# A change to a kernel

A Trainium2 kernel in Tile. Each change is traced through the code before it is run; then its result is given, and at the end why.

## The inputs

The reference program's inputs, by name, type and shape:

~~~text
x: float32 [2, 64, 64, 128]
L0_conv_w_qkv: float32 [128, 384]
L0_conv_pos_emb_h: float32 [127, 32]
L0_conv_pos_emb_w: float32 [127, 32]
L1_conv_norm_a: float32 [128]
L1_conv_norm_b: float32 [128]
L1_conv_Wl: float32 [128, 128]
L1_conv_bl: float32 [128]
L1_conv_Wr: float32 [128, 128]
L1_conv_br: float32 [128]
L1_conv_Wlg: float32 [128, 128]
L1_conv_blg: float32 [128]
L1_conv_Wrg: float32 [128, 128]
L1_conv_brg: float32 [128]
L1_conv_Wog: float32 [128, 128]
L1_conv_bog: float32 [128]
L1_conv_on_a: float32 [128]
L1_conv_on_b: float32 [128]
L1_conv_Wo: float32 [128, 128]
L1_conv_bo: float32 [128]
L2_attn_Wq: float32 [128, 128]
L2_attn_bq: float32 [128]
L2_attn_Wk: float32 [128, 128]
L2_attn_bk: float32 [128]
L2_attn_Wv: float32 [128, 128]
L2_attn_bv: float32 [128]
L2_attn_Wu: float32 [128, 256]
L2_attn_bu: float32 [256]
L2_attn_pos_w: float32 [4095]
L2_attn_ln_gamma: float32 [256]
L2_attn_ln_beta: float32 [256]
L2_attn_Wf: float32 [256, 128]
L2_attn_bf: float32 [128]
L2_ffn_gate_w: float32 [64, 128]
L2_ffn_gate_b: float32 [64]
L2_ffn_weight1: float32 [64, 129, 512]
L2_ffn_weight2: float32 [64, 513, 128]
L3_attn_Wq: float32 [128, 128]
L3_attn_bq: float32 [128]
L3_attn_Wk: float32 [128, 128]
L3_attn_bk: float32 [128]
L3_attn_Wv: float32 [128, 128]
L3_attn_bv: float32 [128]
L3_ffn_router_w: float32 [128, 8]
L3_ffn_router_b: float32 [8]
L3_ffn_expert_w: float32 [8, 128, 128]
L3_ffn_expert_b: float32 [8, 128]
~~~

## The kernel

This version passes the check below. Parts that the changes do not touch are left out, as marked.

~~~python
from contextlib import ExitStack
import concourse.bass as bass
import concourse.tile as tile
from concourse import mybir
from concourse.masks import make_identity, make_upper_triangular
from concourse._compat import with_exitstack
F32 = mybir.dt.float32
AF = mybir.ActivationFunctionType
ALU = mybir.AluOpType
AX = mybir.AxisListType
PSUM = bass.MemoryType.PSUM
P = 128
B = 2
S = 64
L = S * S
NC = L // P
C = 128
NH = 4
HD = C // NH
GROUP = 4
E1 = 64
FF = 512
E2 = 8
AHEAD = 3 * P
def row_bcast(v: bass.AP, n: int) -> bass.AP:
    return bass.AP(tensor=v.tensor, offset=v.offset, ap=[[0, P], [1, n]])
def column(v: bass.AP) -> bass.AP:
    return v.rearrange("(p o) -> p o", o=1)
class Net:
    def __init__(self, ctx, tc, ins, out):
        self.tc, self.nc = tc, tc.nc
        self.ins, self.out = ins, out
        nc = self.nc
        self.const = ctx.enter_context(tc.tile_pool(reuse_waits="tile", name="const", bufs=1))
        self.small = ctx.enter_context(tc.tile_pool(reuse_waits="tile", name="small", bufs=4))
        self.x = self.const.tile([P, B * NC, C], F32, tag="x", name="x")
        src = ins["x"].rearrange("b h w c -> (b h w) c").rearrange("(g p) c -> p g c", p=P)
        for g in range(0, B * NC, 8):
            nc.sync.dma_start(out=self.x[:, g : g + 8, :], in_=src[:, g : g + 8, :])
# ... lines 40 to 53 left out
    def load(self, pool, name, shape, src):
        t = pool.tile(shape, F32, tag=name, name=name)
        self.nc.sync.dma_start(out=t, in_=src)
        return t
    def load_T(self, pool, ps, name, src, rows, cols):
        nc = self.nc
        raw = self.small.tile([P, P], F32, tag="rawT", name=f"{name}_raw", bufs=2)
        nc.sync.dma_start(out=raw[:rows, :cols], in_=src)
        pt = ps.tile([P, 512], F32, tag="misc", name=f"{name}_ps")
        nc.tensor.transpose(pt[:cols, :rows], raw[:rows, :cols], self.ident[:rows, :rows])
# ... lines 64 to 74 stand in the diff
        nc.vector.reciprocal(r, s)
        q = pool.tile([P, n], F32, tag=f"rs_q{n}", name="rs_q")
        nc.vector.tensor_tensor(q, r, r, ALU.mult)
        nc.vector.tensor_tensor(q, q, v, ALU.mult)
        nc.vector.tensor_scalar(q, q, -0.5, 1.5, ALU.mult, ALU.add)
        nc.vector.tensor_tensor(out, r, q, ALU.mult)
    def group_block(self, ps, st, b, g, xT=None):
        nc = self.nc
        pt = ps.tile([P, 512], F32, tag="misc", name=f"gt{b}_{g}")
# ... lines 84 to 87 left out
        nc.vector.bn_stats(st[:, g, :], pt)
        if xT is not None:
            nc.scalar.copy(xT[:, g * 512 : (g + 1) * 512], pt)
    def group_stats(self, ps, st, b):
        nc = self.nc
        mv = self.small.tile([P, 2], F32, tag="gmv", name=f"gmv{b}")
        nc.vector.bn_aggr(mv, st)
        pm = ps.tile([P, 512], F32, tag="misc", name=f"gpm{b}")
        nc.tensor.matmul(pm[:, 0:1], lhsT=self.gmat, rhs=mv[:, 0:1], start=True, stop=True)
        gm = self.small.tile([P, 1], F32, tag="gm", name=f"gm{b}")
        nc.vector.tensor_copy(gm, pm[:, 0:1])
        d = self.small.tile([P, 1], F32, tag="gd", name=f"gd{b}")
        nc.vector.tensor_tensor(d, mv[:, 0:1], gm, ALU.subtract)
        v = self.small.tile([P, 1], F32, tag="gv", name=f"gv{b}")
        nc.vector.scalar_tensor_tensor(v, d, d, mv[:, 1:2], ALU.mult, ALU.add)
        pv = ps.tile([P, 512], F32, tag="misc", name=f"gpv{b}")
        nc.tensor.matmul(pv[:, 0:1], lhsT=self.gmat, rhs=v, start=True, stop=True)
        gr = self.small.tile([P, 1], F32, tag="gr", name=f"gr{b}")
        self.rstd(gr, pv[:, 0:1], 1e-5, 1)
        return gm, gr
    def group_rows(self, ps, gb, stats):
        nc = self.nc
        pb = ps.tile([P, 512], F32, tag="misc", name="gpb")
        for i, t in enumerate(stats):
            nc.tensor.matmul(
                pb[:, i * C : (i + 1) * C],
                lhsT=t.broadcast_to([P, P]),
                rhs=self.ident,
                start=True,
                stop=True,
            )
        nc.vector.tensor_copy(gb, pb[:, : 2 * C])
    def group_norm(self, y, b, g, gb):
        nc = self.nc
        n0 = b * NC + 4 * g
        row = [gb[:, i * C : (i + 1) * C].unsqueeze(1).broadcast_to([P, 4, C]) for i in range(2)]
        nc.vector.tensor_tensor(y, self.x[:, n0 : n0 + 4, :], row[0], ALU.subtract)
        nc.vector.tensor_tensor(y, y, row[1], ALU.mult)
    def row_stats(self, mv, src, tag, bufs=4):
        nc = self.nc
        for i in range(src.shape[1]):
            s6 = self.small.tile([P, 6], F32, tag="lst", name=f"st{tag}_{i}")
            nc.vector.bn_stats(s6, src[:, i, :])
            nc.vector.bn_aggr(mv[:, i, :], s6)
    def normalize(self, out, src, mv, r, i):
        self.nc.vector.tensor_scalar(
            out, src, mv[:, i, 0:1], r[:, i : i + 1], ALU.subtract, ALU.mult
        )
# ... lines 136 to 178 left out
        for i, part in enumerate(parts):
            nc.vector.tensor_reduce(mx[:, i : i + 1], part, AX.X, ALU.max)
        pt = ps.tile([P, 512], F32, tag="misc", name=f"bpt_{tag}")
# ... lines 182 to 204 left out
    def layer0(self, xT, gst, na, nb):
        nc, tc, ins = self.nc, self.tc, self.ins
        with ExitStack() as st:
            wp = st.enter_context(tc.tile_pool(reuse_waits="tile", name="l0w", bufs=1))
# ... lines 209 to 211 left out
            with (
                tc.tile_pool(reuse_waits="tile", name="l0s", bufs=2) as ap,
# ... lines 214 to 221 left out
                    pt = ps.tile([P, 512], F32, tag="misc", name=f"l0pe{n}")
# ... lines 223 to 233 left out
                pg = ps.tile([P, 512], F32, tag="misc", name="l0gram")
# ... lines 235 to 248 left out
                pg = ps.tile([P, 512], F32, tag="misc", name="l0gg")
# ... lines 250 to 263 left out
                pt = ps.tile([P, 512], F32, tag="misc", name="l0traces")
# ... lines 265 to 300 left out
                        pn = ps.tile([P, 512], F32, tag="misc", name=f"l0n{b}_{half}")
# ... lines 302 to 325 left out
            with fits.Else():
                self.l0_any(xT, w, pe)
                with (
                    tc.tile_pool(reuse_waits="tile", name="l0e", bufs=1) as ap,
                    tc.tile_pool(reuse_waits="tile", name="l0ep", bufs=2, space=PSUM) as ps,
                ):
                    gb = ap.tile([P, 2 * C], F32, tag="gb", name="l0gb")
# ... lines 333 to 339 left out
        for _ in self.l1_rows(ps, xT, 0, st, gb):
# ... lines 341 to 344 left out
    def l1_rows(self, ps, xT, b, st, gb):
        nc = self.nc
        self.group_rows(ps, gb, self.group_stats(ps, st, b))
        yield
        y = xT.rearrange("p (n c) -> p n c", c=C)
        mv = self.small.tile([P, NC, 2], F32, tag="l2mv", name=f"l1mv{b}", bufs=2)
        for g in range(NC // 4):
            blk = slice(4 * g, 4 * g + 4)
            self.group_norm(y[:, blk, :], b, g, gb)
            yield
        for n in range(0, NC, 2):
            self.row_stats(mv[:, n : n + 2, :], y[:, n : n + 2, :], f"l1{b}_{n}")
            yield
        r = self.small.tile([P, NC], F32, tag="l2r", name=f"l1r{b}", bufs=2)
        self.rstd(r, mv[:, :, 1], 1e-5, NC)
        m = self.small.tile([P, NC], F32, tag="l1m", name=f"l1m{b}", bufs=1)
        nc.vector.scalar_tensor_tensor(m, mv[:, :, 0], -1.0, r, ALU.mult, ALU.mult)
        yield
        for n in range(NC):
            if n % 2:
                nc.scalar.activation(
                    y[:, n, :], y[:, n, :], AF.Identity, bias=m[:, n : n + 1], scale=r[:, n : n + 1]
                )
            else:
                self.normalize(y[:, n, :], y[:, n, :], mv, r, n)
            if n % 4 == 3:
                yield
    def l1_turn(self, ps, xT, b, g, na, nb):
        nc = self.nc
        blk = slice(g * 512, (g + 1) * 512)
        pt = ps.tile([P, 512], F32, tag="misc", name=f"l1pt{b}_{g}")
        for k in range(4):
            at = g * 512 + k * P
            nc.tensor.transpose(pt[:, k * P : (k + 1) * P], xT[:, at : at + P], self.ident)
        nc.scalar.activation(xT[:, blk], pt, AF.Identity, bias=nb, scale=na)
    def l0_values(self, ps, b, xT, w, v, ones=False):
        nc = self.nc
        for g in range(NC // 4):
            pv = ps.tile([P, 4, C], F32, tag="misc", name=f"l0pv{b}_{g}_{ones}")
# ... lines 384 to 395 left out
    def l0_bounded(self, xT, w, pe, gst, na, nb):
        nc, tc = self.nc, self.tc
        H2 = L // 2
        with (
            tc.tile_pool(reuse_waits="tile", name="l0bw", bufs=1) as wp,
            tc.tile_pool(reuse_waits="tile", name="l0b", bufs=2) as ap,
            tc.tile_pool(reuse_waits="tile", name="l0bp", bufs=2, space=PSUM) as ps,
        ):
# ... lines 404 to 427 left out
            os = wp.tile([P, 2, 512], F32, tag="os", name="l0os")
            nc.vector.memset(os, 0.0)
            units = [(b, pair, half) for b in range(B) for pair in range(2) for half in range(2)]
            made = {}
            side, extra = [], []
            def more():
                if extra and next(extra[0], "end") == "end":
                    extra.pop(0)
            def piece():
                while side:
                    if next(side[0], "end") != "end":
                        return
                    side.pop(0)
            def ready(u):
                while u not in made:
# ... lines 443 to 446 left out
            def values():
                unit, qb, k, es = waiting.pop(0)
# ... lines 449 to 451 left out
                for h in range(2):
                    for r in range(2):
                        rows = slice(64 * r, 64 * r + 64)
                        nc.tensor.matmul(
                            o[64 * h : 64 * h + HD + 1, r, :],
                            lhsT=v1[rows, k, 2 * pair + h, :],
                            rhs=es[rows, h, :],
                            start=(k == 0),
                            stop=(k == NC - 1),
# ... lines 461 to 468 stand in the diff
                    if (b, pair, half, qb) == (0, 1, 1, 3):
                        extra.append(
                            self.l1_first(ps, xT[:, 0, :], gst[:, 0], w[:, : 2 * C], na, nb)
                        )
            def statistics(b, g):
                for _ in range(4):
                    yield
                self.group_block(ps, gst[:, b], b, g)
                yield
            for i, unit in enumerate(units):
                ready(unit)
                qa, ew = made[unit]
# ... lines 481 to 484 left out
                for qb in range(4):
                    qs = slice(qb * 512, (qb + 1) * 512)
                    t = f"{b}_{pair}_{half}_{qb}"
                    for k in range(NC):
                        sc = ps.tile([P, 2, 512], F32, tag="sc", name=f"l0sc{t}_{k}")
                        for h in range(2):
                            rows = slice(64 * h, 64 * h + 64)
                            for c in range(2):
                                k0 = k * P + 64 * c
                                nc.tensor.matmul(
                                    sc[64 * c : 64 * c + 64, h, :],
                                    lhsT=ka[rows, k0 : k0 + 64],
                                    rhs=qa[rows, k // (NC // 2), qs],
                                    start=True,
                                    stop=True,
# ... lines 500 to 508 stand in the diff
                        elif k % 4 == 2:
                            more()
            while waiting:
                values()
            while side:
                piece()
            while extra:
                more()
    def l0_prepare(self, ap, ps, unit, xT, wqk, pe, kas, made):
# ... lines 518 to 520 left out
        H2 = L // 2
        qa = ap.tile([P, 2, H2], F32, tag="qa", name=f"l0qa{t}")
        ew = ap.tile([P, 2, H2], F32, tag="ew", name=f"l0ew{t}")
        for g in range(H2 // 512):
            cols = slice(g * 512, (g + 1) * 512)
            pq = ps.tile([P, 512], F32, tag="misc", name=f"l0pq{t}_{g}")
# ... lines 527 to 533 left out
            nc.scalar.copy(qa[:, 0, cols], pq)
            nc.vector.tensor_copy(qa[:, 1, cols], pq)
            yield
        for g in range(4):
            pw = ps.tile([P, 16, S // 2], F32, tag="misc", name=f"l0pw{t}_{g}")
            for i in range(16):
                y = 16 * g + i
                for lo in (0, 64):
# ... lines 542 to 550 left out
            for h in range(2):
                rows = slice(64 * h, 64 * h + 64)
# ... lines 553 to 556 left out
        for g in range(4):
            ph = ps.tile([P, 8, S], F32, tag="misc", name=f"l0ph{t}_{g}")
            for i in range(8):
                row = 8 * g + i
                at = S - 1 - (half * (S // 2) + row)
# ... lines 562 to 582 left out
                pk = ps.tile([P, 512], F32, tag="misc", name=f"l0pk{b}_{pair}_{g}")
# ... lines 584 to 603 left out
        po = ps.tile([P, 4, 2, 64], F32, tag="misc", name=f"l0po{t}")
# ... lines 605 to 620 left out
    def l0_any(self, xT, w, pe):
        nc, tc = self.nc, self.tc
        with ExitStack() as st:
            ap = st.enter_context(tc.tile_pool(reuse_waits="tile", name="l0a", bufs=1))
            ps = st.enter_context(tc.tile_pool(reuse_waits="tile", name="l0p", bufs=2, space=PSUM))
# ... lines 626 to 643 left out
    def l0_head(self, ap, ps, b, h, xT, w, phT, pwT, ka, v):
# ... lines 645 to 648 left out
        for blk in range(8):
            cols = slice(blk * 512, (blk + 1) * 512)
            pq = ps.tile([P, 512], F32, tag="misc", name=f"pq{t}_{blk}")
# ... lines 652 to 654 left out
            pk = ps.tile([P, 512], F32, tag="misc", name=f"pk{t}_{blk}")
# ... lines 656 to 664 left out
            pw = ps.tile([P, 8, S], F32, tag="misc", name=f"pw{t}_{g}")
# ... lines 666 to 677 left out
            ph = ps.tile([P, 8, S], F32, tag="misc", name=f"ph{t}_{g}")
# ... lines 679 to 690 left out
        for q4 in range(NC // 4):
# ... lines 692 to 716 left out
            os = ap.tile([HD, 4, P], F32, tag="os", name=f"os{t}_{q4}", bufs=2)
            nc.scalar.copy(os, oT[:HD])
            po = ps.tile([P, 4, HD], F32, tag="misc", name=f"po{t}_{q4}")
            for qi in range(4):
                nc.tensor.transpose(po[:, qi, :], os[:, qi, :], self.ident[:HD, :HD])
            for qi in range(4):
                xs = self.x[:, b * NC + 4 * q4 + qi, hs]
                nc.vector.scalar_tensor_tensor(
                    xs, po[:, qi, :], rinv[qi], xs, ALU.mult, ALU.add
# ... lines 726 to 732 stand in the diff
            big = st.enter_context(tc.tile_pool(reuse_waits="tile", name="l1b", bufs=1))
            names = ("l", "r", "lg", "rg", "og")
            wcat = wp.tile([P, 5 * C], F32, tag="wcat", name="wcat")
            bcat = wp.tile([P, 4 * C], F32, tag="bcat", name="bcat")
            for i, n in enumerate(names):
                nc.sync.dma_start(out=wcat[:, i * C : (i + 1) * C], in_=ins[f"L1_conv_W{n}"])
                if i < 4:
                    nc.scalar.dma_start(
                        out=bcat[:, i * C : (i + 1) * C],
                        in_=row_bcast(ins[f"L1_conv_b{n}"], C),
                    )
            bog, ona, onb = (
                self.load(wp, n, [P, 1], column(ins[f"L1_conv_{w}"]))
                for n, w in (
                    ("bog", "bog"),
                    ("ona", "on_a"),
                    ("onb", "on_b"),
# ... lines 750 to 800 stand in the diff
                            p1[:, k, :],
                            lhsT=xnT[:, j + k :: S],
                            rhs=wcat[:, : 4 * C],
                            start=True,
# ... lines 805 to 810 left out
                    gates = t[:, :, 2 * C :]
                    nc.scalar.activation(gates, gates, AF.Sigmoid)
                    for s in range(2):
                        nc.gpsimd.tensor_tensor(
                            lr[:, s, :, j : j + 2].rearrange("p d k -> p k d"),
                            t[:, :, s * C : (s + 1) * C],
# ... lines 817 to 830 stand in the diff
                        d = 8 * d8 + k
                        for b in range(B):
                            rows = slice(b * S, (b + 1) * S)
                            nc.tensor.matmul(
                                pt[rows, k, :],
                                lhsT=lr[rows, 1, d, :],
                                rhs=lr[rows, 0, d, :],
# ... lines 838 to 840 left out
                    nc.scalar.activation(
                        tri[:, :, 8 * d8 : 8 * d8 + 8].rearrange("p j d -> p d j"),
                        pt,
                        AF.Copy,
                        scale=1.0 / S,
                    )
                    xs = self.x[:, 4 * d8 : 4 * d8 + 4, :]
                    nc.vector.tensor_tensor(
                        xs, xs, bo.unsqueeze(1).broadcast_to([P, 4, C]), ALU.add
                    )
                kept = kp.tile([P, 2 * C * S], F32, tag="k", name="kept")
                yT = kept[:, : B * L].rearrange("p (i j) -> p i j", j=S)
# ... lines 853 to 879 stand in the diff
                        nc.tensor.matmul(
                            pt[:, i, :],
                            lhsT=yTf[:, n * P : (n + 1) * P],
                            rhs=wo,
# ... lines 884 to 889 left out
    def l2_table(self, ps, pool, kept):
# ... lines 891 to 903 left out
        at = B * L
        toes, at = kept[:, at : at + AHEAD + L], at + AHEAD + L
        rev = kept[:, at:]
        n = rev.shape[-1] // 512
        def load(lo, hi):
            nc.sync.dma_start(
                out=rev[:, : (hi - lo) * 512],
                in_=bass.AP(
                    tensor=pos_w.tensor,
                    offset=pos_w.offset + lo * 512,
                    ap=[[1, P], [1, (hi - lo) * 512]],
                ),
            )
# ... lines 917 to 923 left out
            pf = ps.tile([P, 512], F32, tag="misc", name=f"l2flip{g}")
# ... lines 925 to 928 left out
    def layer2(self, kept, done, w3):
        nc, tc, ins = self.nc, self.tc, self.ins
        with tc.tile_pool(reuse_waits="tile", name="g2", bufs=1) as gp:
            with tc.tile_pool(reuse_waits="tile", name="g2p", bufs=1, space=PSUM) as ps:
                gwT = self.load_T(gp, ps, "gwT", ins["L2_ffn_gate_w"], E1, C)
            gb = gp.tile([P, 1], F32, tag="gb", name="f2gb")
            for b in range(B):
                rows = slice(b * E1, (b + 1) * E1)
# ... lines 937 to 939 left out
            mv = gp.tile([P, B * NC, 2], F32, tag="mv", name="f2mv")
            r = gp.tile([P, B * NC], F32, tag="r", name="f2r")
            gate = gwT, gb, pr, mx, mv, r
# ... lines 943 to 945 left out
    def layer2_attn(self, gate, kept, w3):
        nc, tc, ins = self.nc, self.tc, self.ins
        with ExitStack() as st:
            wp = st.enter_context(tc.tile_pool(reuse_waits="tile", name="l2w", bufs=1))
            ps = st.enter_context(tc.tile_pool(reuse_waits="tile", name="l2p", bufs=2, space=PSUM))
            ap = st.enter_context(tc.tile_pool(reuse_waits="tile", name="l2a", bufs=2))
            NB = L // 512
# ... lines 953 to 967 left out
            tri = wp.tile([P, P], F32, tag="tri", name="tri")
# ... lines 969 to 985 left out
            stats = {}
            queries, selfs, poss, cats = {}, {}, {}, {}
            gwT, gb, pr, gmx, gmv, gr = gate
            now = [0]
            jobs = {}
            def add(key, pieces, gen, after=None):
                job = [pieces, gen, now[0]]
                if after is None:
                    jobs[key] = job
                    return
                rest = list(jobs.items())
                at = [k for k, _ in rest].index(after) + 1 if after in jobs else 0
                rest.insert(at, (key, job))
                jobs.clear()
                jobs.update(rest)
            def piece(key):
                job = jobs[key]
                job[0] = max(1, job[0] - 1) if job[0] else 0
                wait = next(job[1], "end")
                if wait == "end":
                    jobs.pop(key, None)
                else:
                    job[2] = now[0] + (wait or 0)
            def finish(key):
                while key in jobs:
                    piece(key)
# ... lines 1012 to 1021 left out
                nc.vector.tensor_tensor(out, r, q, ALU.mult)
            def columns(out, lhsT, rhs, start=True, stop=True):
                for lo in range(0, lhsT.shape[-1], 32):
                    part = slice(lo, lo + 32)
# ... lines 1026 to 1050 stand in the diff
                if add_back:
                    xs = self.x[:, b * NC + 4 * g : b * NC + 4 * g + 4, :]
# ... lines 1053 to 1059 stand in the diff
                columns(pk, wk, xT)
                nc.scalar.activation(kT[:, g * 512 : (g + 1) * 512], pk, AF.Silu, bias=bk)
                yield
                pv = ps.tile([P, 4, C], F32, tag="misc", name=f"l2pv{b}_{g}")
# ... lines 1064 to 1071 left out
                part = v[:, 4 * g : 4 * g + 4, :]
                nc.vector.tensor_tensor(
                    part, pv, bv.unsqueeze(1).broadcast_to([P, 4, C]), ALU.add
                )
                nc.scalar.activation(part, part, AF.Silu)
                yield
            def add_up(b):
                for g in range(NB - 1, 0, -1):
                    finish(("keys", b, g))
# ... lines 1081 to 1086 left out
                    if g < NB - 1:
# ... lines 1088 to 1099 left out
                pq = ps.tile([P, 512], F32, tag="misc", name=f"l2pq{b}_{qb}")
# ... lines 1101 to 1106 left out
                    pu = ps.tile([P, 512], F32, tag="misc", name=f"l2pu{b}_{qb}_{k}")
# ... lines 1108 to 1110 left out
            def positions(b, qb, i):
# ... lines 1112 to 1115 left out
                for k in range(n):
                    lo = AHEAD + (4 * qb - k) * P
# ... lines 1118 to 1133 left out
            def at(i):
                return order[i][0] * NC + 4 * order[i][1]
            def join(i):
# ... lines 1137 to 1142 left out
                    pt = ps.tile([P, 4, C], F32, tag="misc", name=f"l2st{i}_{k}")
# ... lines 1144 to 1148 left out
                for j in range(4):
                    s6 = self.small.tile([P, 6], F32, tag="lst", name=f"l2js{i}_{j}")
                    nc.vector.bn_stats(s6, a[:, j, :])
                    nc.vector.bn_aggr(mv[:, j, :], s6)
                var = self.small.tile([P, 8], F32, tag="l2jv", name=f"l2jv{i}", bufs=2)
# ... lines 1154 to 1168 left out
            def gate_stats(i, var):
                n0 = at(i)
                for j in range(4):
                    s6 = self.small.tile([P, 6], F32, tag="lst", name=f"f2st{i}_{j}")
# ... lines 1173 to 1175 left out
            def logits(i):
                n0 = at(i)
                b, g = order[i]
                pt = ps.tile([P, 512], F32, tag="misc", name=f"f2t{i}")
                xn = ap.tile([P, 4, C], F32, tag="xn", name=f"f2xn{i}")
# ... lines 1181 to 1183 left out
                xT = ap.tile([P, 512], F32, tag="xT", name=f"f2xT{i}", bufs=3)
                nc.vector.tensor_copy(xT, pt)
                yield 1
                rows = slice(b * E1, (b + 1) * E1)
                pl = ps.tile([P, 512], F32, tag="misc", name=f"f2l{i}")
# ... lines 1189 to 1204 left out
                    pa = ps.tile([P, 512], F32, tag="misc", name=f"l2pa{i}_{k}")
# ... lines 1206 to 1214 left out
                po = ps.tile([P, 4, C], F32, tag="misc", name=f"l2po{i}")
# ... lines 1216 to 1231 left out
            def scores(i, k):
# ... lines 1233 to 1252 left out
                    out.append((sc, ap.tile([P, 2, 512], F32, tag="es", name=f"l2es{t}", bufs=8)))
                for pair, (sc, es) in enumerate(out):
                    part = es[:, :, off:]
# ... lines 1256 to 1258 left out
                    lo = off
                    if diag:
                        lo = off + P
# ... lines 1262 to 1264 left out
                    if lo < 512:
                        nc.vector.tensor_scalar(
                            es[:, :, lo:], sc[:, :, lo:], root, None, ALU.mult
                        )
                    nc.gpsimd.tensor_tensor(part, part, part, ALU.mult)
                for half, (_, es) in enumerate(out):
                    raw[half].append((i, k, off, es))
                ess[i, k] = [es for _, es in out]
            def silu(half):
                i, k, off, es = raw[half].pop(0)
                nc.scalar.activation(es[:, :, off:], es[:, :, off:], AF.Silu)
# ... lines 1276 to 1278 left out
            def values():
                i, k, off = squared.pop(0)
                es = ess.pop((i, k))
# ... lines 1282 to 1285 left out
                for h in range(NH):
                    hs = slice(h * HD, (h + 1) * HD)
                    nc.tensor.matmul(
                        avs[i][hs, off:],
                        lhsT=v[:, k, hs],
                        rhs=es[h // 2][:, h % 2, off:],
# ... lines 1292 to 1294 left out
                if last:
                    if i >= 3:
                        finish(("join", i - 3))
                    selfs[i] = ap.tile([P, 512], F32, tag="selfT", name=f"l2sT{b}_{qb}", bufs=3)
# ... lines 1299 to 1305 stand in the diff
                finish(key)
            due = 0.0
            for i, (b, qb) in enumerate(order):
# ... lines 1309 to 1321 stand in the diff
                elif i == NB - 1:
                    for g in (7, 6, 5, 4, 0, 1, 2, 3):
                        add(("keys", 1, g), 3, keys(1, g))
                    add(("sums", 1), 0, add_up(1))
                    add(("prepare", NB), 4, prepare(*order[NB], NB))
                elif i + 1 < len(order):
                    add(("prepare", i + 1), 4, prepare(*order[i + 1], i + 1), after=("none",))
                for k in range(nk):
# ... lines 1330 to 1337 left out
                    due += sum(job[0] for job in jobs.values()) / left
                    while due >= 1:
                        ready = [key for key, job in jobs.items() if job[2] <= now[0]]
                        if not ready:
                            break
                        due -= min(1, jobs[ready[0]][0])
                        piece(ready[0])
                    now[0] += 1
            for half in range(2):
                while raw[half]:
                    silu(half)
            while squared:
                values()
            while jobs:
                finish(next(iter(jobs)))
            last = len(order) - 1
            var = self.small.tile([P, 4], F32, tag="l2jv4", name="f2var", bufs=1)
            gate_stats(last, var)
# ... lines 1356 to 1358 left out
    def layer2_ffn(self, gate):
        nc, tc, ins = self.nc, self.tc, self.ins
        NT, NR, NF = 4, E1 // 4, FF // P
        WIN = 2 * NR + 2
        with ExitStack() as st:
            wp = st.enter_context(tc.tile_pool(reuse_waits="tile", name="f2w", bufs=1))
            ap = st.enter_context(tc.tile_pool(reuse_waits="tile", name="f2a", bufs=1))
            ps = st.enter_context(tc.tile_pool(reuse_waits="tile", name="f2p", bufs=3, space=PSUM))
            ws = st.enter_context(tc.tile_pool(reuse_waits="tile", name="f2s", bufs=12))
            _, _, pr, mx, mv, r = gate
            def weights(kind, e):
                wt = ws.tile([P, NT * WIN * NR], F32, tag="w", name=f"f2w{kind}_{e}")
                wt = wt[:, : NT * FF].rearrange("p (j f) -> p j f", j=NT)
                src = ins[f"L2_ffn_weight{kind}"][e::NR]
                if kind == 1:
                    src = src[:, :C, :].rearrange("j d h -> d j h")
                else:
                    src = src[:, :FF, :].rearrange("j (p c) o -> p j (c o)", c=NF)
# ... lines 1377 to 1404 left out
                pt = ps.tile([P, 4, P], F32, tag="misc", name=f"f2prT{g}")
# ... lines 1406 to 1409 left out
            for b in range(B):
                pp = ps.tile([P, E1], F32, tag="pp", name=f"f2pp{b}", bufs=1)
                for n in range(NC):
                    if n % 4 == 0:
                        xn = ap.tile([P, 4, C], F32, tag="xn", name=f"f2xp{b}_{n}", bufs=3)
                    at = b * NC + n
# ... lines 1416 to 1446 left out
            pt = ps.tile([P, NF, P], F32, tag="misc", name="f2hidT")
# ... lines 1448 to 1467 left out
            pt = ps.tile([P, C], F32, tag="misc", name="f2sort")
# ... lines 1469 to 1479 left out
                    ps.tile([P, 4, C], F32, tag="misc", name=f"f2y{b}_{g}") for b in range(B)
# ... lines 1481 to 1496 left out
        nc, tc, ins = self.nc, self.tc, self.ins
        first, kept = ExitStack(), ExitStack()
        xp = first.enter_context(tc.tile_pool(reuse_waits="tile", name="l01", bufs=1))
        na = self.load(xp, "na", [P, 1], column(ins["L1_conv_norm_a"]))
        nb = self.load(xp, "nb", [P, 1], column(ins["L1_conv_norm_b"]))
        gst = xp.tile([P, B, NC // 4, 6], F32, tag="gst", name="gst")
        xT = xp.tile([P, B, L], F32, tag="xT", name="xT")
# ... lines 1504 to 1519 left out
    def layer3(self, weights):
        nc, tc, ins = self.nc, self.tc, self.ins
        G = B * NC
        with ExitStack() as st:
            wp = st.enter_context(tc.tile_pool(reuse_waits="tile", name="l3e", bufs=1))
# ... lines 1525 to 1535 left out
            self.xnT = wp.tile([P, B, L], F32, tag="xnT", name="f3xnT")
# ... lines 1537 to 1549 left out
        nc, ins = self.nc, self.ins
# ... lines 1551 to 1555 left out
        pt = ps.tile([P, 512], F32, tag="misc", name="l3wps")
# ... lines 1557 to 1563 left out
        pt = ps.tile([P, 512], F32, tag="misc", name="l3nps")
# ... lines 1565 to 1573 left out
        pt = ps.tile([P, 512], F32, tag="misc", name="l3sps")
# ... lines 1575 to 1596 left out
        mv = pool.tile([P, 4, 2], F32, tag="mv4", name=f"{tag}mv", bufs=2)
        r = pool.tile([P, 4], F32, tag="r4", name=f"{tag}r", bufs=2)
        for i in range(4):
            s6 = self.small.tile([P, 6], F32, tag="lst", name=f"{tag}st{i}")
# ... lines 1601 to 1604 left out
    def l3_transposed(self, ap, ps, out, n0, mv, r, tag, xn=None):
        nc = self.nc
        pt = ps.tile([P, 512], F32, tag="misc", name=f"{tag}t")
        if xn is None:
            xn = ap.tile([P, 4, C], F32, tag="xn", name=f"{tag}xn", bufs=2)
# ... lines 1610 to 1618 left out
        mv, r = self.l3_stats(ap, n0, t)
# ... lines 1620 to 1622 left out
        pq = ps.tile([P, 512], F32, tag="misc", name=f"{t}pq")
# ... lines 1624 to 1632 left out
        mv, r = self.l3_stats(ap, n0, t)
# ... lines 1634 to 1637 left out
        pl = ps.tile([P, 4, E2], F32, tag="misc", name=f"{t}pl")
# ... lines 1639 to 1690 left out
        pt = ps.tile([P, 512], F32, tag="misc", name=f"{tag}wT{g4}")
# ... lines 1692 to 1695 left out
        pb = ps.tile([P, 4, C], F32, tag="misc", name=f"{tag}pb{g4}")
# ... lines 1697 to 1700 left out
    def l3_bounded(self, w):
        nc, tc = self.nc, self.tc
        scale = (2.0 * C) ** -0.5
        NB = L // 512
        with (
            tc.tile_pool(reuse_waits="tile", name="l3ba", bufs=2) as ap,
            tc.tile_pool(reuse_waits="tile", name="l3bp", bufs=2, space=PSUM) as ps,
        ):
# ... lines 1709 to 1711 left out
            jobs = {}
# ... lines 1713 to 1717 left out
            def finish(key):
                while key in jobs:
                    if next(jobs[key], "end") == "end":
                        del jobs[key]
            def keys(b, g):
                return self.l3_qkv(ap, ps, w, b, g, qT, kTs[b], vs[b], "l3f")
            def end(b, qb, oT, acc):
                t = f"l3_{b}_{qb}"
                os = ap.tile([P, 512], F32, tag="os", name=f"os{t}", bufs=1)
# ... lines 1727 to 1730 left out
                po = ps.tile([P, 4, C], F32, tag="misc", name=f"po{t}")
# ... lines 1732 to 1739 left out
                pr = ps.tile([P, 4], F32, tag="sum", name=f"pr{t}", bufs=1)
# ... lines 1741 to 1757 left out
            def values():
                b, qb, k2, es, oT, acc = waiting.pop(0)
# ... lines 1760 to 1770 left out
                if k2 == NC // 2 - 1:
# ... lines 1772 to 1779 left out
                    if b == 0:
                        jobs["keys", 1, qb] = keys(1, qb)
                        if qb == NB - 1:
                            jobs["route", 0] = self.f3_route(ap, 0, NC, "f3r0")
                            for g4 in range(NB):
                                jobs["bias", g4] = self.f3_bias(ap, ps, w, g4, "f3f")
                    elif qb == NB - 2:
                        jobs["route", 1] = self.f3_route(ap, NC, NC - 4, "f3r1")
                        for g4 in range(NB, 2 * NB - 1):
                            jobs["bias", g4] = self.f3_bias(ap, ps, w, g4, "f3f")
            for g in range(NB):
                jobs["keys", 0, g] = keys(0, g)
            for b in range(B):
                for qb in range(NB):
                    finish(("keys", b, qb))
                    oT = None
                    for k2 in range(NC // 2):
                        t = f"l3_{b}_{qb}_{k2}"
                        finish(("keys", b, k2 // 2))
# ... lines 1799 to 1808 left out
                        if k2 == 0:
                            es = acc = ap.tile([P, 2, 512], F32, tag="acc", name=f"acc{t}")
                        else:
                            es = ap.tile([P, 2, 512], F32, tag="es", name=f"es{t}", bufs=3)
                        nc.scalar.activation(es, sc, AF.Exp, scale=scale)
                        if waiting:
                            values()
                        if oT is None:
                            oT = ps.tile([P, 512], F32, tag="oT", name=f"oT{t}", bufs=1)
                        waiting.append((b, qb, k2, es, oT, acc))
                        piece()
                        if b == 0 and qb == 0:
                            piece()
            values()
            while jobs:
                piece()
    def l3_any(self, w):
        nc, tc = self.nc, self.tc
        NB = L // 512
        with (
            tc.tile_pool(reuse_waits="tile", name="l3aa", bufs=1) as ap,
            tc.tile_pool(reuse_waits="tile", name="l3ap", bufs=2, space=PSUM) as ps,
        ):
            for b in range(B):
                qT = ap.tile([P, L], F32, tag="qT", name=f"l3aqT{b}")
                kT = ap.tile([P, L], F32, tag="kT", name=f"l3akT{b}")
                v = ap.tile([P, NC, C], F32, tag="v", name=f"l3av{b}")
                for g in range(NB):
                    for _ in self.l3_qkv(ap, ps, w, b, g, qT, kT, v, "l3a"):
                        pass
# ... lines 1839 to 1863 left out
                    py = ps.tile([P, 512], F32, tag="misc", name=f"py{t}")
# ... lines 1865 to 1885 left out
    def l3_experts(self, w):
        nc, tc = self.nc, self.tc
        H = E2 // 2
        dst = self.out.rearrange("b h w c -> (b h w) c").rearrange("(g p) c -> p g c", p=P)
        with (
            tc.tile_pool(reuse_waits="tile", name="f3a", bufs=3) as ap,
            tc.tile_pool(reuse_waits="tile", name="f3p", bufs=2, space=PSUM) as ps,
            tc.tile_pool(reuse_waits="tile", name="f3b", bufs=1) as bp,
        ):
            late = self.f3_late(bp, ps, w)
            for n in range(B * NC):
# ... lines 1897 to 1900 left out
                for half in range(2):
                    es = slice(H * half, H * half + H)
# ... lines 1903 to 1915 left out
                for e in range(H):
                    nc.scalar.activation(
# ... lines 1918 to 1920 left out
                        scale=self.wt[:, n, H + e : H + e + 1],
# ... lines 1922 to 1942 left out
    given = {k: _np.ascontiguousarray(v) for k, v in inputs.items()}
    pos = given.pop("L2_attn_pos_w")
    at = _np.minimum(L - 1 + P - 1 - _np.arange(L + P - 1), len(pos) - 1)
# ... lines 1946 to 1958 left out
~~~

## The check

Each version is built for the chip and then run in the instruction-level simulator with its race detector on. The run must end, and the outputs must be finite and agree with the reference within bounds. A version can fail by a data race, a semaphore race, a deadlock, NaN or inf, wrong values, a read of memory that it has not written, or a refusal by the build. The simulator fills memory that was never written with NaN and refuses most reads of bytes that still belong to an earlier tile. Tile gives a tile its slot at its first write; tiles of one tag take their slots in the order in which the code first writes them, while other ready work may be reordered; a deadlock over slots is found when the kernel is built.

## Change 1, to the kernel above

~~~diff
--- before.py
+++ after.py
@@ -64,11 +64,14 @@
         t = pool.tile([cols, rows], F32, tag=name, name=name)
         nc.scalar.copy(t, pt[:cols, :rows])
         return t
-    def rstd(self, out, var, eps, n, pool=None):
+    def rstd(self, out, var, eps, n, pool=None, scale=1.0):
         nc = self.nc
         pool = pool or self.small
         v = pool.tile([P, n], F32, tag=f"rs_v{n}", name="rs_v")
-        nc.vector.tensor_scalar(v, var, eps, None, ALU.add)
+        if scale == 1.0:
+            nc.vector.tensor_scalar(v, var, eps, None, ALU.add)
+        else:
+            nc.vector.tensor_scalar(v, var, scale, eps, ALU.mult, ALU.add)
         s = pool.tile([P, n], F32, tag=f"rs_s{n}", name="rs_s")
         nc.scalar.activation(s, v, AF.Sqrt)
         r = pool.tile([P, n], F32, tag=f"rs_r{n}", name="rs_r")
@@ -461,8 +464,7 @@
                         )
                 if k == NC - 1:
                     rows = slice(0, 64 + HD + 1)
-                    nc.scalar.copy(os[rows, 0, :], o[rows, 0, :])
-                    nc.vector.tensor_copy(os[rows, 1, :], o[rows, 1, :])
+                    nc.scalar.copy(os[rows], o[rows])
                     side.insert(0, self.l0_finish(ap, ps, unit, qb, os))
                     if pair == 1 and (b, half, qb) != (B - 1, 1, 3):
                         extra.append(statistics(b, 4 * half + qb))
@@ -500,9 +502,9 @@
                                 )
                         es = ap.tile([P, 2, 512], F32, tag="es", name=f"l0es{t}_{k}", bufs=3)
                         nc.scalar.activation(es, sc, AF.Exp)
-                        nc.vector.tensor_tensor(es, es, ew[:, :, qs], ALU.mult)
                         if len(waiting) == 2:
                             values()
+                        nc.vector.tensor_tensor(es, es, ew[:, :, qs], ALU.mult)
                         waiting.append((unit, qb, k, es))
                         if k % 2:
                             piece()
@@ -726,7 +728,6 @@
                 )
     def layer1(self, xT, gst, na, nb, xp, kp):
         nc, tc, ins = self.nc, self.tc, self.ins
-        GN = 16
         with ExitStack() as st:
             wp = st.enter_context(tc.tile_pool(reuse_waits="tile", name="l1w", bufs=1))
             sp = st.enter_context(tc.tile_pool(reuse_waits="tile", name="l1n", bufs=2))
@@ -750,51 +751,62 @@
                 )
             )
             wo = self.load(wp, "wo", [P, C], ins["L1_conv_Wo"])
-            bo = self.load(wp, "bo", [P, C], row_bcast(ins["L1_conv_bo"], C))
             def stats(src, tag):
-                mv = sp.tile([P, GN, 2], F32, tag="mv", name=f"l1mv{tag}")
-                self.row_stats(mv, src, f"l1{tag}")
-                r = sp.tile([P, GN], F32, tag="r", name=f"l1r{tag}")
-                self.rstd(r, mv[:, :, 1], 1e-5, GN, sp)
-                m = sp.tile([P, GN], F32, tag="m", name=f"l1m{tag}")
-                nc.vector.scalar_tensor_tensor(m, mv[:, :, 0], -1.0, r, ALU.mult, ALU.mult)
-                return mv, r, m
+                n = src.shape[1]
+                st = sp.tile([P, 16, 6], F32, tag="st", name=f"l1st{tag}")
+                for i in range(n):
+                    nc.vector.bn_stats(st[:, i, :], src[:, i, :])
+                t = sp.tile([P, 3, 16], F32, tag="sum", name=f"l1sum{tag}")
+                mean, d, m2 = t[:, 0, :n], t[:, 1, :n], t[:, 2, :n]
+                nc.vector.tensor_tensor(d, st[:, :n, 1], st[:, :n, 4], ALU.subtract)
+                nc.vector.tensor_tensor(m2, st[:, :n, 2], st[:, :n, 5], ALU.add)
+                nc.vector.scalar_tensor_tensor(d, d, C / 4.0, d, ALU.mult, ALU.mult)
+                nc.vector.tensor_tensor(m2, m2, d, ALU.add)
+                r = sp.tile([P, 16], F32, tag="r", name=f"l1r{tag}")
+                self.rstd(r[:, :n], m2, 1e-5, n, sp, 1.0 / C)
+                nc.vector.tensor_tensor(mean, st[:, :n, 1], st[:, :n, 4], ALU.add)
+                m = sp.tile([P, 16], F32, tag="m", name=f"l1m{tag}")
+                nc.vector.scalar_tensor_tensor(m[:, :n], mean, -0.5, r[:, :n], ALU.mult, ALU.mult)
+                return r, m
             def norm(rows, i, given, scalar):
-                mv, r, m = given
+                r, m = given
                 if scalar:
                     nc.scalar.activation(
                         rows, rows, AF.Identity, bias=m[:, i : i + 1], scale=r[:, i : i + 1]
                     )
                 else:
-                    self.normalize(rows, rows, mv, r, i)
-            gate = big.tile([P, B, L], F32, tag="gate", name="l1gate")
+                    nc.vector.tensor_scalar(
+                        rows, rows, r[:, i : i + 1], m[:, i : i + 1], ALU.mult, ALU.add
+                    )
+            gate = big.tile([P, B * L], F32, tag="gate", name="l1gate")
             with tc.tile_pool(reuse_waits="tile", name="l1p", bufs=6, space=PSUM) as ps:
-                def gates(b, g):
-                    blk = slice(g * 512, (g + 1) * 512)
-                    pg = ps.tile([P, 512], F32, tag="misc", name=f"l1pg{b}_{g}")
-                    nc.tensor.matmul(
-                        pg, lhsT=wcat[:, 4 * C :], rhs=xT[:, b, blk], start=True, stop=True
-                    )
-                    nc.scalar.activation(gate[:, b, blk], pg, AF.Identity, bias=bog)
                 self.group_block(ps, gst[:, 1], 1, NC // 4 - 1)
                 gb = sp.tile([P, 2 * C], F32, tag="gb", name="l1gb", bufs=1)
-                rows = self.l1_rows(ps, xT[:, 1, :], 1, gst[:, 1], gb)
-                next(rows)
-                for g in range(NC // 4):
-                    gates(0, g)
-                for _ in rows:
-                    pass
-                for g in range(NC // 4):
-                    self.l1_turn(ps, xT[:, 1, :], 1, g, na, nb)
-                    gates(1, g)
+                self.group_rows(ps, gb, self.group_stats(ps, gst[:, 1], 1))
+                y = xT[:, 1, :].rearrange("p (n c) -> p n c", c=C)
+                for blocks in (range(3), range(3, 6), range(6, 8)):
+                    lo, hi = 4 * blocks[0], 4 * blocks[-1] + 4
+                    for g in blocks:
+                        self.group_norm(y[:, 4 * g : 4 * g + 4, :], 1, g, gb)
+                    given = stats(y[:, lo:hi, :], lo)
+                    for n in range(lo, hi):
+                        norm(y[:, n, :], n - lo, given, hi < NC or n % 2)
+                    for g in blocks:
+                        self.l1_turn(ps, xT[:, 1, :], 1, g, na, nb)
             xnT = xT.rearrange("p b l -> p (b l)")
-            gate = gate.rearrange("p b l -> p (b l)")
             lr = kp.tile([P, 2, C, S], F32, tag="k", name="lr")
             with (
                 tc.tile_pool(reuse_waits="tile", name="l1t", bufs=3) as tp,
                 tc.tile_pool(reuse_waits="tile", name="l1q", bufs=3, space=PSUM) as ps,
             ):
                 for j in range(0, S, 2):
+                    if j % 4 == 2:
+                        blk = slice((j // 4) * 512, (j // 4 + 1) * 512)
+                        pg = ps.tile([P, 512], F32, tag="pg", name=f"l1pg{j}", bufs=2)
+                        nc.tensor.matmul(
+                            pg, lhsT=wcat[:, 4 * C :], rhs=xnT[:, blk], start=True, stop=True
+                        )
+                        nc.scalar.activation(gate[:, blk], pg, AF.Sigmoid, bias=bog)
                     p1 = ps.tile([P, 2, 4 * C], F32, tag="lr", name=f"l1p1_{j}")
                     for k in range(2):
                         nc.tensor.matmul(
@@ -817,14 +829,13 @@
                             t[:, :, (2 + s) * C : (3 + s) * C],
                             ALU.mult,
                         )
-                    if j % 8 == 6:
-                        part = gate[:, (j // 8) * 1024 : (j // 8 + 1) * 1024]
-                        nc.scalar.activation(part, part, AF.Sigmoid)
             with (
                 tc.tile_pool(reuse_waits="tile", name="l1u", bufs=2) as up,
                 tc.tile_pool(reuse_waits="tile", name="l1v", bufs=5, space=PSUM) as ps,
             ):
                 tri = xp.tile([P, S, C], F32, tag="xT", name="tri")
+                bo = up.tile([P, C], F32, tag="bo", name="bo", bufs=1)
+                nc.sync.dma_start(out=bo, in_=row_bcast(ins["L1_conv_bo"], C))
                 for d8 in range(C // 8):
                     pt = ps.tile([P, 8, S], F32, tag="misc", name=f"l1tri{d8}")
                     for k in range(8):
@@ -853,27 +864,29 @@
                 toeplitz = self.l2_table(ps, wp, kept)
                 gateT = gate.rearrange("p (i j) -> p i j", j=S)
                 next(toeplitz)
-                for g in range(S // GN):
-                    if g > 1:
+                at = 0
+                for g, n in enumerate((8, 16, 16, 16, 8)):
+                    if g in (2, 3):
                         next(toeplitz)
-                    given = stats(tri[:, GN * g : GN * (g + 1), :], f"o{g}")
-                    for lo in range(0, GN, 4):
-                        j0 = GN * g + lo
+                    given = stats(tri[:, at : at + n, :], f"o{g}")
+                    for lo in range(0, n, 4):
+                        j0 = at + lo
                         pt = ps.tile([P, 4, P], F32, tag="misc", name=f"l1yt{j0}")
                         for k in range(4):
                             norm(tri[:, j0 + k, :], lo + k, given, k)
                             nc.tensor.transpose(pt[:, k, :], tri[:, j0 + k, :], self.ident)
                         yn = up.tile([P, 4, P], F32, tag="yn", name=f"l1yn{j0}")
                         nc.scalar.activation(yn, pt, AF.Identity, bias=onb, scale=ona)
-                        eng = nc.vector if g == S // GN - 1 and lo % 8 else nc.gpsimd
+                        eng = nc.vector if j0 >= S - 16 and j0 % 8 else nc.gpsimd
                         eng.tensor_tensor(
                             yT[:, :, j0 : j0 + 4],
                             yn.rearrange("p k i -> p i k"),
                             gateT[:, :, j0 : j0 + 4],
                             ALU.mult,
                         )
+                    at += n
                 yTf = yT.rearrange("p i j -> p (i j)")
-                for g in range(B * NC // 4):
+                for g in (0, 7, 1, 2, 3, 4, 5, 6, *range(8, 16)):
                     pt = ps.tile([P, 4, C], F32, tag="misc", name=f"l1o{g}")
                     for i in range(4):
                         n = 4 * g + i
@@ -1026,25 +1039,35 @@
                     nc.tensor.matmul(
                         out[part], lhsT=lhsT[:, part], rhs=rhs, start=start, stop=stop
                     )
-            def norm_stats(b):
-                mv = self.small.tile([P, NC, 2], F32, tag="l2mv", name=f"l2mv{b}", bufs=2)
-                for n in range(NC):
-                    s6 = self.small.tile([P, 6], F32, tag="lst", name=f"l2st{b}_{n}")
-                    nc.vector.bn_stats(s6, self.x[:, b * NC + n, :])
-                    nc.vector.bn_aggr(mv[:, n, :], s6)
-                    if n % 4 == 3:
-                        yield 1
-                r = self.small.tile([P, NC], F32, tag="l2r", name=f"l2rs{b}", bufs=2)
-                self.rstd(r, mv[:, :, 1], 1e-5, NC)
-                stats[b] = mv, r
+            def norm_stats(b, part, groups):
+                if part == 0:
+                    stats[b] = (
+                        self.small.tile([P, NC, 2], F32, tag="l2mv", name=f"l2mv{b}", bufs=2),
+                        self.small.tile([P, NC], F32, tag="l2r", name=f"l2rs{b}", bufs=2),
+                        {},
+                    )
+                mv, r, where = stats[b]
+                lo = hi = 4 * len(where)
+                for g in groups:
+                    where[g] = hi
+                    for n in range(4 * g, 4 * g + 4):
+                        s6 = self.small.tile([P, 6], F32, tag="lst", name=f"l2st{b}_{n}")
+                        nc.vector.bn_stats(s6, self.x[:, b * NC + n, :])
+                        nc.vector.bn_aggr(mv[:, hi, :], s6)
+                        hi += 1
+                    yield 1
+                pool = self.small if hi - lo == NC else wp
+                self.rstd(r[:, lo:hi], mv[:, lo:hi, 1], 1e-5, hi - lo, pool)
             def transposed(b, g, kind, add_back):
-                mv, r = stats[b]
+                mv, r, where = stats[b]
                 t = f"{b}_{g}{kind}"
                 xn = ap.tile([P, 4, C], F32, tag="xn", name=f"l2xn{t}")
                 pt = ps.tile([P, 512], F32, tag="misc", name=f"l2t{t}")
                 for i in range(4):
                     n = 4 * g + i
-                    self.normalize(xn[:, i, :], self.x[:, b * NC + n, :], mv, r, n)
+                    self.normalize(
+                        xn[:, i, :], self.x[:, b * NC + n, :], mv, r, where[g] + i
+                    )
                     nc.tensor.transpose(pt[:, i * P : (i + 1) * P], xn[:, i, :], self.ident)
                 xT = ap.tile([P, 512], F32, tag="xT", name=f"l2xT{t}", bufs=3)
                 nc.vector.tensor_copy(xT, pt)
@@ -1053,7 +1076,12 @@
                     nc.gpsimd.tensor_tensor(xs, xs, xn, ALU.add)
                 return xT
             def keys(b, g, add_back=False):
-                finish(("stats", b))
+                part = 0
+                while ("stats", b, part) in jobs or part == 0:
+                    finish(("stats", b, part))
+                    part += 1
+                    if g in stats[b][2]:
+                        break
                 xT = transposed(b, g, "k", add_back)
                 yield
                 pk = ps.tile([P, 512], F32, tag="misc", name=f"l2pk{b}_{g}")
@@ -1299,7 +1327,8 @@
                     nc.vector.tensor_copy(selfs[i], avs[i])
                     add(("join", i), 3, join(i), after=("pos", i))
                     add(("out", i), 4, output(i), after=("join", i))
-            add(("stats", 0), 0, norm_stats(0))
+            parts = (0, 7), (1, 2), (3, 4), (5, 6)
+            add(("stats", 0, 0), 0, norm_stats(0, 0, parts[0]))
             add(("keys", 0, 0), 3, keys(0, 0))
             add(("prepare", 0), 4, prepare(0, 7, 0, add_back=False))
             for key in list(jobs):
@@ -1309,13 +1338,15 @@
                 finish(("prepare", i))
                 nk = 4 * qb + 4
                 if i == 0:
+                    for part in range(1, 4):
+                        add(("stats", 0, part), 0, norm_stats(0, part, parts[part]))
                     for g in range(1, NB):
                         add(("keys", 0, g), 3, keys(0, g, add_back=(g == 7)))
                     add(("sums", 0), 0, add_up(0))
                 if i == 2:
                     add(("layer 3",), 4, self.l3_weights(wp, ps, w3, take))
                 if i == 4:
-                    add(("stats", 1), 0, norm_stats(1))
+                    add(("stats", 1, 0), 0, norm_stats(1, 0, range(NB)))
                 add(("pos", i), nk + 1, positions(b, qb, i))
                 if i + 1 < NB:
                     add(("prepare", i + 1), 4, prepare(*order[i + 1], i + 1), after=("none",))
~~~

### Trace

1. The hunks, in order.
- `rstd` gains `scale`. With a scale other than 1.0, `v = var*scale + eps`.
- Layer 0: two copies of `o` into `os` become one ACT copy of both banks.
- Layer 0: the multiply of `es` by `ew` moves behind `values()`.
- Layer 1: `GN` goes and `bo` leaves `wp`. `stats` works on raw `bn_stats` fields (tags `st`, `sum`, `r`, `m`), and `norm` uses `r` and `m`. The b=1 rows run in batches of 3, 3 and 2 groups. Gate matmuls move into the `j` loop (tag `pg`, `bufs=2`).
- Layer 1: the late Sigmoid goes, and `bo` is loaded into `up`.
- Layer 1: output statistics run in chunks 8,16,16,16,8, and the projection order becomes 0,7,1..6,8..15.
- Layer 2: `norm_stats` is split into parts, with a map `where` from group to row of `mv`/`r`. `keys` finishes parts, and the queue gets new keys.

2. `rstd`. `tensor_scalar(v, var, scale, eps, ALU.mult, ALU.add)` has two immediates. Callers without `scale` take the old branch. For n=12, 8 and 16 the tags differ (`rs_v12` and so on), so every tile matches its operand's width.

3. `os[rows]` from `o[rows]`. The rows are 0..96, and both halves are the same bytes as in the two former copies. The source covers two banks, 1024 fp32 per partition, and the Trainium skill gives ScalarE 4K for PSUM. Does it copy PSUM rows 33..63, which the printed matmuls do not write? Exactly that region was read before in two pieces, and no new byte enters. The writer of those rows, if any, is in lines 404 to 427, left out.

4. `es` order. At trip k, `waiting` holds k-2 and k-1, and `values()` pops k-2. `es_k` was written by Exp before and is multiplied before it is appended, so it cannot be popped unmultiplied. With three slots, `es_k` takes the slot of `es_{k-3}`, whose last reader was issued at trip k-1. No slot wait points forward.

5. The algebra of `stats`. With halves of 64 elements each, total M2 is M2a + M2b + (64·64/128)d² = sum + 32d², and `C / 4.0` is 32. Then `1.0 / C` gives the variance. The mean is half of the sum of fields 1 and 4, and `m = (sum)*(-0.5)*r` is -mean·r. So `rows*r + m` is the normalised row. This takes fields 2 and 5 as count times variance; the printed lines do not state the field layout, but the `C / 4.0` and `1.0 / C` factors fit that layout consistently. Every column read, `[:n]`, is written by `for i in range(n)`.

6. Batches for b=1. They are lo,hi = 0,12; 12,24; 24,32. The index `n - lo` stays below 12. `group_norm` writes y blocks from `self.x`, statistics read them, `norm` rewrites in place, and `l1_turn` transposes all four 128-column pieces into `pt` before writing the same 512 columns. Block g of `y` is exactly columns 512g..512g+511, so no batch touches another.

7. Gates. j = 2,6,..,62 gives j//4 = 0..15, 16 blocks of 512 = 8192 columns, all of `gate`. `xnT` is complete by then, and `tri` takes the `xT` slot only after the tile's readers, which include these matmuls. PSUM: `lr` is [P,2,512] fp32, two banks, three buffers, 6 banks; `pg` is 1 bank times 2. The sum is 8 of 8. Is another PSUM pool open? `l1p` is closed by its `with` before `l1q` opens, and `l1v` opens afterwards. It just fits on the printed lines.

8. `bo` is written by its DMA under that name in `up`, before the `d8` loop adds it. `up` also covers the rest of the block. The SBUF change is small: `st` 768 B and `sum` 384 B, less `mv` 256 B, plus a few narrow `rs_` tags. The pool total cannot be formed.

9. Output chunks. `at` runs 0, 8, 24, 40, 56, then 64. `next(toeplitz)` is called once before and at g = 2 and 3, three calls as before. The vector choice `j0 >= S - 16 and j0 % 8` picks 52 and 60, the old pair. The reordered projection reads `yTf` after all of it is written; lines 884 to 889 are left out.

10. Layer 2, before the loop. `("stats",0,0)` covers groups 0 and 7: `where` = {0:0, 7:4}. `keys(0,0)` and `prepare(0,7,0)` find both, and `for key in list(jobs)` finishes them.

11. Can parts 1..3 interleave? `lo = hi = 4 * len(where)` is taken when a part starts, and `where[g]` is set before the part's `rstd`. If part 1 paused after group 1 (`yield 1`) and part 2 started, part 2 would take lo = 12, and group 2 would later also take 12: a collision. Also, `keys(0,1)` would break at part 0 with `r` unwritten. So the pieces' order decides.

12. The queue at i=0: stats 1, 2, 3, keys 1..7, sums, pos, then `prepare 1`, which `after=("none",)` inserts at index 0. The sum of pieces is 21+33+4 = 58 against a `left` that is not printed, about 32 if it counts the remaining k; due is then 1.8 at k=0, and `ready[0]` is `prepare 1`. Its opening lines are left out. It adds xn back into x by default (only `prepare 0` is passed False, and `keys(0,7)` adds instead), so for right values in the passing code it must come after the keys of its own group. From the front of the queue, that needs it to finish those keys itself.

13. If order[1] is (0,6), that finish enters `keys(0,6)` with parts 1, 2 and 3 all in `jobs` and unstarted: part 0 is a no-op, then 1, 2 and 3 are finished in turn, and 6 appears in `where` after part 3. Starts are lo = 8, 16, 24; rows 8..31 are filled in order without collision, and each `rstd` has run. Later `keys` find their group at once, with `r` complete. The fragile case of step 11 is then never reached. The four small tags `rs_*8` in `wp`, one buffer each, are used strictly one part after another.

14. For b=1 there is one part over `range(NB)`; `keys(1,g)` always finishes part 0 first, since `part == 0` admits the loop. Its 32 columns take the tags in `small` as before.

15. Weighing. No printed line yields a certain fault. The riskiest new access is `r[:, where[g] + i]` in `transposed` for b=0. It is closed by `finish(("stats", b, part))`, provided that `prepare 1` at the head of the queue drives all parts first; that rests on the add-back argument, not on a printed line. Next is the full 8-bank PSUM use. The forecast is that the version passes, with the scheduler of layer 2 as the remaining doubt.

Verdict before the run: it passes the check (chance of passing: 77 in 100).

### Result

The version read memory that it had not written, or went out of bounds.

~~~text
RuntimeError: Attempt to read data for sbuf tensor l2rs0_51343 (id: 4825) accessed memory that's uninitialized
~~~

## Trying a fix

Step 11 has the fault: l2rs0 is the b=0 tile `r`, and `where[g]` admits its unwritten columns while a part waits. Keys cannot restore order, since their loop stops at a finished part. Fixed starts, late publication and a guard in `transposed` cover every caller.

~~~diff
--- before.py
+++ after.py
@@ -1048,7 +1048,6 @@
                     )
                 mv, r, where = stats[b]
-                lo = hi = 4 * len(where)
+                lo = hi = 8 * part
                 for g in groups:
-                    where[g] = hi
                     for n in range(4 * g, 4 * g + 4):
                         s6 = self.small.tile([P, 6], F32, tag="lst", name=f"l2st{b}_{n}")
@@ -1059,5 +1058,10 @@
                 pool = self.small if hi - lo == NC else wp
                 self.rstd(r[:, lo:hi], mv[:, lo:hi, 1], 1e-5, hi - lo, pool)
+                where.update((g, lo + 4 * j) for j, g in enumerate(groups))
             def transposed(b, g, kind, add_back):
+                for part in range(4):
+                    finish(("stats", b, part))
+                    if g in stats[b][2]:
+                        break
                 mv, r, where = stats[b]
                 t = f"{b}_{g}{kind}"
@@ -1077,10 +1081,4 @@
                 return xT
             def keys(b, g, add_back=False):
-                part = 0
-                while ("stats", b, part) in jobs or part == 0:
-                    finish(("stats", b, part))
-                    part += 1
-                    if g in stats[b][2]:
-                        break
                 xT = transposed(b, g, "k", add_back)
                 yield
~~~

Parts start at columns 0, 8, 16 and 24 in any order, and b=1 keeps 0 to 31. A group appears in `where` only after its `rstd`; `transposed` finishes parts until then, and absent keys cost nothing. No tile is added. The remaining risk is a later fault that the stopped run hid, in left-out layer 2 lines or in the values. Chance of passing: 86 in 100.

The patched version passed the check.

The pass confirms the group of edits; none was tested alone, nor was it run on a chip. It cures the fault and keeps the split; a late group still drains every earlier part. "their loop stops at a finished part" is not true of part 0, which `part == 0` lets through, and a break at a started part suffices for the early read. No run names the reader.

## Why change 1 failed

A consumer may read a value only after that value has been written; an entry set before that write proves nothing. The message reports the unwritten read; the mechanism comes from the code: weight 0 leaves `due` unchanged and `yield 1` takes a started part out of `ready`, so the next starts. Before the change, `finish(("stats", b))` drained one job. A chip would normalise with stale bytes (not run).

The trace in hindsight. Step 13 went wrong. Step 11 had posed the exact fault, and step 13 closed it with "If order[1] is (0,6)", a value that is not printed. Step 12's support for it, that `prepare 1` must "finish those keys itself", does not follow: the keys of group 0 are already finished before the loop, so a prepare for group 0 would need no other part.

Step 12 took the printed loop only as far as its first pick, `prepare 1`. What was never traced is how the loop goes on from there: `due -= min(1, jobs[ready[0]][0])` and `job[2] = now[0] + (wait or 0)` can leave several parts paused at once. `keys(0, 1)` is then the likely first reader, though the opening lines of `prepare` are left out.

Step 15 rested on the same proviso, that `prepare 1` drives all parts first, which did not hold; it kept the doubt but ranked it below a pass. The total of 58 in step 12 recounts correctly. The patched version no longer depends on the order of parts 1 to 3. The fix's "in any order" does not cover part 0, which still has to start first because it makes `stats[b]`.

To carry over. When one generator job is split into parts under such a job queue, check that the consumer waits for the write of the values it reads rather than for a map entry set before that write, and pause each part at every `yield`, with weight 0 jobs followed through one tick.
